# A change to a kernel

A Trainium2 kernel in Tile for eight cores. Each change is traced through the code before it is run; then its result is given, and at the end why.

## The inputs

From the reference program:

~~~python
kernel_name = 'mk_sandwich_d1_jaxref_r4_1c79d3'
~~~

The reference program's inputs, by name, type and shape, before any split over the cores:

~~~text
L0_attn_hidden_states: bfloat16 [4, 1024, 256]
L0_attn_Wq: bfloat16 [256, 256]
L0_attn_Wk: bfloat16 [256, 256]
L0_attn_fc1_w: bfloat16 [16, 1]
L0_attn_fc1_b: bfloat16 [16]
L0_attn_fc2_w: bfloat16 [256, 16]
L0_attn_fc2_b: bfloat16 [256]
L0_ffn_gate_w: bfloat16 [256, 8]
L0_ffn_gate_b: bfloat16 [8]
L0_ffn_w1: bfloat16 [8, 256, 1024]
L0_ffn_b1: bfloat16 [8, 1024]
L0_ffn_w2: bfloat16 [8, 1024, 256]
L0_ffn_b2: bfloat16 [8, 256]
~~~

## The kernel

This version passes the check below.

~~~python
import numpy as np
import ml_dtypes
import concourse.bass as bass
from concourse import mybir
from concourse.libnrt import (
    TRN2_NUM_CORES_PER_NODE,
    PhysicalAddress,
    get_dma_mask_from_physical,
    logical_to_physical_core_id,
)
from concourse.kernels.custom_comms.operand import DstId, remote_transfer
F32 = mybir.dt.float32
F16 = mybir.dt.float16
I32 = mybir.dt.int32
BF = mybir.dt.bfloat16
U32 = mybir.dt.uint32
AF = mybir.ActivationFunctionType
OP = mybir.AluOpType
EPS = 1e-5
NEG = -1e30
def input_shard_spec():
    return {"L0_attn_hidden_states": (("core_a", "core_b"), None, None)}
def _plan(node):
    phys = [logical_to_physical_core_id(lg, node, trn_type="TRN2") for lg in range(TRN2_NUM_CORES_PER_NODE)]
    plan = {}
    for lg, ps in enumerate(phys):
        chip = phys[lg - lg % 8 : lg - lg % 8 + 8]
        masks = [get_dma_mask_from_physical(p, chip[0]) for p in chip]
        plan[ps] = (lg % 8, chip[0], masks[lg % 8], sum(bin(m).count("1") for m in masks))
    return plan
def _tables():
    d = 256
    inv = (np.float32(32.0) ** (-np.arange(0, d, 2, dtype=np.float32) / np.float32(d))).astype(np.float32)
    pos = np.arange(1024, dtype=np.float32)
    ang = (inv[:, None] * pos[None, :]).astype(np.float32)
    return (
        np.cos(ang).astype(ml_dtypes.bfloat16),
        np.sin(ang).astype(ml_dtypes.bfloat16),
    )
def _consts():
    cos, sin = _tables()
    qi, ki = np.meshgrid(np.arange(128), np.arange(128), indexing="ij")
    tri = np.where(ki <= qi, 0.0, NEG)
    dyn = np.zeros((2, 128, 2304), np.float32)
    for c in range(2):
        order = [2 * i + (c if o == 0 else 1 - c) for i in range(4) for o in range(2)]
        for k, t in enumerate((cos, sin)):
            tt = t.astype(np.float32).reshape(128, 8, 128)[:, order]
            dyn[c, :, 256 + 1024 * k : 256 + 1024 * (k + 1)] = tt.reshape(128, 1024)
        dyn[c, :, 0:128] = tri
        dyn[c, :, 128:256] = NEG if c == 0 else 0.0
    dyn = dyn.astype(ml_dtypes.bfloat16)
    mats = np.zeros((128, 384), np.float32)
    mats[:, 0:128] = np.eye(128)
    mats[:, 128:256] = np.triu(np.ones((128, 128)), 1)
    mats[:, 256:384] = 1.0
    mats = mats.astype(ml_dtypes.bfloat16)
    iota = np.broadcast_to(np.arange(1, 513, dtype=np.float16)[None], (128, 512))
    io = np.zeros((128, 16), np.float32)
    io[:, 0:8] = np.arange(8)[None]
    io[:, 8:16] = np.arange(128)[:, None] + 128 * np.arange(8)[None]
    raw = np.concatenate([np.ascontiguousarray(iota).view(np.int16), io.view(np.int16)], axis=1)
    return dyn, mats, np.ascontiguousarray(raw).view(ml_dtypes.bfloat16)
def kernel(tc, ins, outs):
    nc = tc.nc
    x = ins["L0_attn_hidden_states"]
    out = outs[0]
    wq, wk = ins["L0_attn_Wq"], ins["L0_attn_Wk"]
    fc1w, fc1b = ins["L0_attn_fc1_w"], ins["L0_attn_fc1_b"]
    fc2w, fc2b = ins["L0_attn_fc2_w"], ins["L0_attn_fc2_b"]
    gw, gb = ins["L0_ffn_gate_w"], ins["L0_ffn_gate_b"]
    w1, b1, w2, b2 = ins["L0_ffn_w1"], ins["L0_ffn_b1"], ins["L0_ffn_w2"], ins["L0_ffn_b2"]
    ET = mybir.EngineType
    dyn_np, mats_np, raw_np = _consts()
    dyn_d = nc.inline_tensor(dyn_np, name="c_dyn")
    mats_d = nc.inline_tensor(mats_np, name="c_mats")
    raw_d = nc.inline_tensor(raw_np, name="c_raw")
    pid = nc.sync.partition_id()
    c = nc.sync.snap(pid % 2)
    import contextlib
    with contextlib.ExitStack() as es:
        P = es.enter_context(tc.sbuf_pool(name="pers", bufs=1))
        att = contextlib.ExitStack()
        W = att.enter_context(tc.sbuf_pool(name="work", bufs=2))
        def st(shape, dt, name):
            return P.tile(shape, dt, name=name)
        xg4 = [st([128, 2, 2, 256], BF, f"x{h}") for h in range(2)]
        xv = x[0].rearrange("(i two p) d -> two p i d", two=2, p=128)
        for h in range(2):
            for o in range(2):
                src = xv[bass.ds(c, 1)] if o == 0 else xv[bass.ds(1 - c, 1)]
                nc.sync.dma_start(out=xg4[h][:, :, o, :], in_=src[0, :, 2 * h : 2 * h + 2, :])
        def xtile(j):
            return xg4[j // 4][:, (j % 4) // 2, j % 2]
        cst = st([128, 384], BF, "cst")
        nc.scalar.dma_start(out=cst[:], in_=mats_d[:, :])
        ident, UT, ONE = cst[:, 0:128], cst[:, 128:256], cst[:, 256:384]
        wqk = st([128, 2, 2, 256], BF, "wqk")
        nc.scalar.dma_start(out=wqk[:, 0], in_=wk[:, :].rearrange("(h p) d -> p h d", p=128))
        nc.scalar.dma_start(out=wqk[:, 1], in_=wq[:, :].rearrange("(h p) d -> p h d", p=128))
        dyn = st([128, 2304], BF, "dyn")
        nc.sync.dma_start(out=dyn[:], in_=dyn_d[:, :, :][bass.ds(c, 1)][0])
        maskt = dyn[:, 0:256]
        cs = dyn[:, 256:2304].rearrange("p (k j q) -> p k j q", k=2, q=128)
        fw = st([128, 2, 113], BF, "fw")
        nc.gpsimd.memset(fw[:], 0.0)
        fws = st([128, 2, 17], BF, "fws")
        nc.gpsimd.dma_start(out=fws[:, :, 0:16], in_=fc2w[:, :].rearrange("(h p) k -> p h k", p=128))
        nc.gpsimd.dma_start(out=fws[:, :, 16:17], in_=fc2b[:].rearrange("(h p k) -> p h k", p=128, k=1))
        gwt = st([128, 2, 8], BF, "gwt")
        nc.gpsimd.dma_start(out=gwt[:], in_=gw[:, :].rearrange("(h p) e -> p h e", p=128))
        f1 = st([128, 2, 16], BF, "f1")
        nc.gpsimd.dma_start(out=f1[:, 0], in_=fc1w[:, :].rearrange("a b -> b a").partition_broadcast(128))
        nc.gpsimd.dma_start(out=f1[:, 1], in_=fc1b[:].partition_broadcast(128))
        gbt = st([128, 8], BF, "gbt")
        nc.gpsimd.dma_start(out=gbt[:], in_=gb[:].partition_broadcast(128))
        b1r = st([80, 128], BF, "b1r")
        nc.gpsimd.dma_start(out=b1r[0:64], in_=b1[:, :].rearrange("e (f p) -> (e f) p", p=128))
        nc.gpsimd.dma_start(out=b1r[64:80], in_=b2[:, :].rearrange("e (h p) -> (e h) p", p=128))
        w1t = [st([128, 2, 1024], BF, f"w1t{e}") for e in range(8)]
        w2t = [st([128, 8, 256], BF, f"w2t{e}") for e in range(8)]
        raw = st([128, 544], BF, "raw")
        for e in range(8):
            nc.sync.dma_start(out=w1t[e][:], in_=w1[e].rearrange("(h p) f -> p h f", p=128))
            nc.sync.dma_start(out=w2t[e][:], in_=w2[e].rearrange("(f p) d -> p f d", p=128))
            if e == 0:
                nc.sync.dma_start(out=raw[:], in_=raw_d[:, :])
        iota = raw[:, 0:512].bitcast(F16)
        iot = raw[:, 512:544].bitcast(F32)
        io8 = iot[:, 0:8]
        zz = st([128, 512], BF, "zz")
        nc.vector.memset(zz[:], 0.0)
        mhalf = st([128, 8], F32, "mhalf")
        nc.gpsimd.memset(mhalf[:], -0.5)
        H = [st([128, 113], BF, f"H{i}") for i in range(4)]
        for i in range(4):
            nc.vector.memset(H[i][:], 0.0)
            nc.vector.memset(H[i][:, 64:65], 1.0)
            nc.vector.memset(H[i][:, 112:113], 1.0)
        Fm = st([113, 264], BF, "Fm")
        nc.vector.memset(Fm[:], 0.0)
        onesf = st([128, 8], F32, "onesf")
        nc.vector.memset(onesf[:], 1.0)
        epst = st([128, 1], F32, "epst")
        nc.vector.memset(epst[:], EPS)
        every = [st([128, 8, 256], BF, f"every{i}") for i in range(4)]
        for i in range(4):
            nc.vector.memset(every[i][:], 0.0)
        yT = st([128, 2, 1536], BF, "yT")
        yes = [st([128, 2, 512], BF, f"ye{k}") for k in range(2)]
        nc.vector.memset(yes[0][:], 0.0)
        nc.vector.memset(yes[1][:], 0.0)
        def rstd(out_ap, var_ap, n, name, pool):
            t = pool.tile([128, n], F32, name=name + "ln", bufs=4)
            nc.scalar.activation(out=t[:], in_=var_ap, func=AF.Ln, bias=epst[:, 0:1])
            nc.scalar.activation(out=out_ap, in_=t[:], func=AF.Exp, scale=-0.5)
        def junk(n, cols=512):
            for _ in range(n):
                nc.tensor.matmul(jk[:, 0:cols], zz[:, 0:128], zz[:, 0:cols], start=True, stop=True)
        xnT = [st([128, 2, 512], BF, f"xnT{g}") for g in range(2)]
        wT = [st([128, 2, 256], BF, f"wT{k}") for k in range(2)]
        kT = [st([128, 2, 512], BF, f"kT{g}") for g in range(2)]
        qT = [st([128, 2, 256], BF, f"qT{g}") for g in range(2)]
        xoT = [st([128, 2, 256], BF, f"xoT{p}") for p in range(2)]
        rawx = st([128, 4, 8], F32, "rawx")
        nG = st([128, 8], F32, "nG")
        oacc = [st([128, 1], F32, f"oacc{i}") for i in range(4)]
        x1 = [st([128, 256], F32, f"x1{i}") for i in range(4)]
        hib = st([128, 4, 256], BF, "hib")
        c2 = st([128, 4], F32, "c2")
        lg = [st([128, 8], F32, f"lg{i}") for i in range(4)]
        mx = st([128, 4, 8], F32, "mx")
        mi = st([128, 4, 8], U32, "mi")
        b1c = st([128, 80], F32, "b1c")
        b2c = b1c[:, 64:80]
        with tc.psum_pool(name="psA", bufs=2) as PS, tc.manual_schedule(
            engines={ET.PE, ET.Activation, ET.DVE, ET.Pool}
        ):
            nc.scalar.preload_act_table_set("natural_log_exp_and_others")
            jk = PS.tile([128, 512], F32, name="jk", tag="sc")
            junk(5)
            for k in range(2):
                pt = PS.tile([128, 2, 256], BF, name="pt", tag="tp")
                for dh in range(2):
                    for ih in range(2):
                        nc.tensor.transpose(
                            pt[:, ih, dh * 128 : (dh + 1) * 128],
                            wqk[:, k, dh, ih * 128 : (ih + 1) * 128],
                            ident,
                        )
                nc.scalar.copy(out=wT[k][:], in_=pt[:])
            mvs, rs = {}, {}
            def ln1_stats(p):
                mv = W.tile([128, 2, 2], F32, name="l1mv", bufs=4)
                s6 = W.tile([128, 2, 6], F32, name="l1s6", bufs=4)
                for t in range(2):
                    nc.vector.bn_stats(out=s6[:, t], in_=xtile(2 * p + t))
                for t in range(2):
                    nc.vector.bn_aggr(out=mv[:, t], in_=s6[:, t])
                r = W.tile([128, 2], F32, name="l1r", bufs=4)
                rstd(r[:], mv[:, :, 1], 2, "l1", W)
                mvs[p], rs[p] = mv, r
            def ln1_apply(p):
                mv, r = mvs[p], rs[p]
                pt = PS.tile([128, 2, 256], BF, name="ptx", tag="tp")
                for t in range(2):
                    xn = W.tile([128, 256], BF, name="xn", bufs=4)
                    nc.vector.tensor_scalar(
                        out=xn[:], in0=xtile(2 * p + t), scalar1=mv[:, t, 0:1], scalar2=r[:, t : t + 1],
                        op0=OP.subtract, op1=OP.mult,
                    )
                    for h in range(2):
                        nc.tensor.transpose(
                            pt[:, h, t * 128 : (t + 1) * 128], xn[:, h * 128 : (h + 1) * 128], ident
                        )
                nc.scalar.copy(out=xnT[p // 2][:, :, (p % 2) * 256 : (p % 2 + 1) * 256], in_=pt[:])
            kr, qr = {}, {}
            def kproj(g):
                kr[g] = W.tile([128, 2, 512], BF, name="kr")
                for dh in range(2):
                    pk = PS.tile([128, 512], F32, name="pk", tag="pj")
                    for ih in range(2):
                        nc.tensor.matmul(
                            pk[:], wT[0][:, ih, dh * 128 : (dh + 1) * 128], xnT[g][:, ih],
                            start=(ih == 0), stop=(ih == 1),
                        )
                    nc.scalar.copy(out=kr[g][:, dh], in_=pk[:])
            def qproj(g):
                qr[g] = W.tile([128, 2, 256], BF, name="qr")
                pk = PS.tile([128, 2, 256], F32, name="pk", tag="pj")
                for dh in range(2):
                    for ih in range(2):
                        own = xnT[g][:, ih].rearrange("p (i two q) -> p i two q", two=2, q=128)[:, :, 0, :]
                        nc.tensor.matmul(
                            pk[:, dh], wT[1][:, ih, dh * 128 : (dh + 1) * 128], own,
                            start=(ih == 0), stop=(ih == 1),
                        )
                nc.scalar.copy(out=qr[g][:], in_=pk[:])
            def rope(dst, src, cosap, sinap, shape, eng=None):
                eng = eng or nc.vector
                a = W.tile([128] + shape, BF, name="ra", tag="ra%d" % len(shape))
                b = W.tile([128] + shape, BF, name="rb", tag="rb%d" % len(shape))
                eng.tensor_mul(out=a[:], in0=src, in1=cosap)
                eng.tensor_mul(out=b[:], in0=src, in1=sinap)
                eng.tensor_sub(out=dst[:, 0], in0=a[:, 0], in1=b[:, 1])
                eng.tensor_add(out=dst[:, 1], in0=a[:, 1], in1=b[:, 0])
            def krope(g):
                t = [
                    cs[:, k, 4 * g : 4 * g + 4, :].rearrange("p j q -> p (j q)").unsqueeze(1).to_broadcast([128, 2, 512])
                    for k in range(2)
                ]
                rope(kT[g][:], kr[g][:], t[0], t[1], [2, 512])
            def qrope(g, eng=None):
                t = [
                    cs[:, k].rearrange("p (i two) q -> p i two q", two=2)[:, 2 * g : 2 * g + 2, 0, :]
                    .unsqueeze(1).to_broadcast([128, 2, 2, 128])
                    for k in range(2)
                ]
                v = lambda ap: ap.rearrange("p h (i q) -> p h i q", q=128)
                rope(v(qT[g][:]), v(qr[g][:]), t[0], t[1], [2, 2, 128], eng)
            def rawT(p):
                px = PS.tile([128, 2, 256], BF, name="px", tag="pj")
                for t in range(2):
                    for h in range(2):
                        nc.tensor.transpose(
                            px[:, h, t * 128 : (t + 1) * 128], xtile(4 * p + 2 * t)[:, h * 128 : (h + 1) * 128], ident
                        )
                nc.scalar.copy(out=xoT[p][:], in_=px[:])
            junk(3)
            ln1_stats(0)
            rawT(0)
            junk(1)
            ln1_stats(1)
            ln1_apply(0)
            junk(1)
            ln1_stats(2)
            ln1_apply(1)
            rawT(1)
            ln1_stats(3)
            ln1_apply(2)
            kproj(0)
            qproj(0)
            ln1_apply(3)
            def score(i):
                nfull = 256 * i + 256
                ps = PS.tile([128, 1024], F32, name="ps", tag="sc")
                for b0 in range(0, nfull, 512):
                    n = min(512, nfull - b0)
                    last = b0 + n == nfull
                    for dh in range(2):
                        nc.tensor.matmul(
                            ps[:, b0 : b0 + n], qT[i // 2][:, dh, (i % 2) * 128 : (i % 2 + 1) * 128],
                            kT[b0 // 512][:, dh, 0:n], start=(dh == 0), stop=(dh == 1),
                        )
                        if last and dh == 0:
                            nc.tensor.matmul(
                                ps[:, 256 * i : 256 * i + 256], ident, maskt, start=False, stop=False,
                                skip_group_check=True,
                            )
                ex = W.tile([128, 1024], BF, name="ex")
                nc.scalar.activation(
                    out=ex[:, :nfull], in_=ps[:, :nfull], func=AF.Exp, scale=1.0 / 16, accum_out=oacc[i][:]
                )
            krope(0)
            qrope(0)
            junk(1)
            kproj(1)
            qproj(1)
            junk(2)
            nc.gpsimd.tensor_copy(out=fw[:, :, 0:16], in_=fws[:, :, 0:16])
            nc.gpsimd.tensor_copy(out=fw[:, :, 32:48], in_=fws[:, :, 0:16])
            nc.gpsimd.tensor_copy(out=fw[:, :, 96:112], in_=fws[:, :, 0:16])
            nc.gpsimd.tensor_copy(out=fw[:, :, 64:65], in_=fws[:, :, 16:17])
            nc.gpsimd.tensor_copy(out=fw[:, :, 112:113], in_=fws[:, :, 16:17])
            pf = PS.tile([128, 384], BF, name="pf", tag="tp")
            for h in range(2):
                nc.tensor.transpose(pf[0:113, h * 128 : (h + 1) * 128], fw[:, h], ident)
            nc.tensor.transpose(pf[:, 256:336], b1r[:], cst[0:80, 0:80])
            nc.scalar.copy(out=Fm[0:65, 0:256], in_=pf[0:65, 0:256])
            nc.scalar.copy(out=b1c[:], in_=pf[:, 256:336])
            pg0 = PS.tile([128, 64], F32, name="pg0", tag="pj")
            for h in range(2):
                nc.tensor.matmul(pg0[0:113, 0:8], fw[:, h], gwt[:, h], start=(h == 0), stop=(h == 1))
            for h in range(2):
                nc.tensor.matmul(pg0[:, 8:16], ONE, gwt[:, h], start=(h == 0), stop=(h == 1))
            for i in range(4):
                for h in range(2):
                    nc.tensor.matmul(
                        pg0[:, 16 + 8 * i : 24 + 8 * i], xoT[i // 2][:, h, (i % 2) * 128 : (i % 2 + 1) * 128], gwt[:, h],
                        start=(h == 0), stop=(h == 1),
                    )
            nc.scalar.copy(out=Fm[0:65, 256:264], in_=pg0[0:65, 0:8])
            fhi = st([113, 8], BF, "fhi")
            nc.scalar.copy(out=fhi[96:113], in_=pg0[96:113, 0:8])
            krope(1)
            qrope(1)
            score(0)
            score(1)
            nc.vector.tensor_sub(out=Fm[96:113, 256:264], in0=pg0[96:113, 0:8], in1=fhi[96:113])
            nc.scalar.activation(out=nG[:], in_=pg0[:, 8:16], func=AF.Copy, scale=-1.0)
            nc.scalar.copy(out=rawx[:].rearrange("p i e -> p (i e)"), in_=pg0[:, 16:48])
            py = {}
            r2, r3, mva, mvb, lx, ht, pht = {}, {}, {}, {}, {}, {}, {}
            def chain(i):
                def fc_a():
                    ht[i] = W.tile([128, 16], F32, name="ht", bufs=4)
                    nc.vector.scalar_tensor_tensor(
                        out=ht[i][:], in0=f1[:, 0], scalar=oacc[i][:, 0:1], in1=f1[:, 1], op0=OP.mult, op1=OP.add
                    )
                def fc_b():
                    nc.vector.tensor_scalar_max(
                        out=H[i][:, 0:112].rearrange("p (a k) -> p a k", k=16)[:, 0:7:6, :],
                        in0=ht[i][:].unsqueeze(1).to_broadcast([128, 2, 16]), scalar1=0.0,
                    )
                def fc_c():
                    nc.vector.scalar_tensor_tensor(
                        out=H[i][:, 32:48], in0=ht[i][:], scalar=0.0, in1=H[i][:, 0:16], op0=OP.max, op1=OP.subtract
                    )
                    ph = PS.tile([113, 128], BF, name="ph", tag="tp")
                    nc.tensor.transpose(ph[:], H[i][:], ident)
                    pht[i] = ph
                def fc_d():
                    HT = W.tile([113, 128], BF, name="HT")
                    nc.vector.tensor_copy(out=HT[:], in_=pht[i][:])
                    py[i] = PS.tile([128, 264], F32, name="py", tag="tp" if i == 2 else "pj")
                    nc.tensor.matmul(py[i][:], HT[:], Fm[:], start=True, stop=True)
                def y_stats():
                    s6 = W.tile([128, 6], F32, name="s6a", bufs=4)
                    mva[i] = s6, W.tile([128, 2], F32, name="mva", bufs=4)
                    nc.vector.bn_stats(out=s6[:], in_=py[i][:, 0:256])
                def y_aggr():
                    s6, mva[i] = mva[i]
                    nc.vector.bn_aggr(out=mva[i][:], in_=s6[:])
                def y_rstd():
                    ve = W.tile([128, 1], F32, name="ve2", bufs=4)
                    r2[i] = W.tile([128, 1], F32, name="r2", bufs=4)
                    nc.vector.tensor_scalar_add(out=ve[:], in0=mva[i][:, 1:2], scalar1=EPS)
                    nc.gpsimd.tensor_tensor(out=r2[i][:], in0=ve[:], in1=mhalf[:, 0:1], op=OP.pow)
                def x_make():
                    nc.vector.scalar_tensor_tensor(
                        out=x1[i][:], in0=py[i][:, 0:256], scalar=r2[i][:, 0:1], in1=xtile(2 * i),
                        op0=OP.mult, op1=OP.add,
                    )
                def l_make():
                    lx[i] = W.tile([128, 8], F32, name="lx", bufs=4)
                    nc.vector.scalar_tensor_tensor(
                        out=lx[i][:], in0=py[i][:, 256:264], scalar=r2[i][:, 0:1], in1=rawx[:, i],
                        op0=OP.mult, op1=OP.add,
                    )
                def x_stats():
                    s6 = W.tile([128, 6], F32, name="s6b", bufs=4)
                    mvb[i] = s6, W.tile([128, 2], F32, name="mvb", bufs=4)
                    nc.vector.bn_stats(out=s6[:], in_=x1[i][:])
                def x_aggr():
                    s6, mvb[i] = mvb[i]
                    nc.vector.bn_aggr(out=mvb[i][:], in_=s6[:])
                    r3[i] = W.tile([128, 1], F32, name="r3", bufs=4)
                    rstd(r3[i][:], mvb[i][:, 1:2], 1, "l3", W)
                def l_mean():
                    nc.vector.scalar_tensor_tensor(
                        out=lx[i][:], in0=nG[:], scalar=mvb[i][:, 0:1], in1=lx[i][:], op0=OP.mult, op1=OP.add
                    )
                def l_scale():
                    nc.vector.scalar_tensor_tensor(
                        out=lg[i][:], in0=lx[i][:], scalar=r3[i][:, 0:1], in1=gbt[:], op0=OP.mult, op1=OP.add
                    )
                def top_v():
                    nc.vector.max(out=mx[:, i], in_=lg[i][:])
                def top_i():
                    nc.vector.max_index(out=mi[:, i], in_max=mx[:, i], in_values=lg[i][:])
                return [
                    (0.15, 0.13, fc_a), (0.09, 0.13, fc_b), (0.09, 0.4, fc_c), (0.13, 0.45, fc_d),
                    (0.33, 0.13, y_stats), (0.08, 0.13, y_aggr), (0.07, 0.75, y_rstd),
                    (0.40, 0.0, x_make), (0.14, 0.0, l_make), (0.34, 0.13, x_stats),
                    (0.08, 0.13, x_aggr), (0.14, 0.5, l_mean), (0.14, 0.13, l_scale),
                    (0.08, 0.13, top_v), (0.08, 0.0, top_i),
                ]
            def finish(i):
                nm = W.tile([128, 1], F32, name="nm3", bufs=4)
                nc.gpsimd.tensor_scalar(
                    out=c2[:, i : i + 1], in0=mva[i][:, 0:1], scalar1=r2[i][:, 0:1], scalar2=-1.0,
                    op0=OP.mult, op1=OP.mult,
                )
                nc.gpsimd.tensor_scalar(
                    out=nm[:], in0=mvb[i][:, 0:1], scalar1=r3[i][:, 0:1], scalar2=-1.0, op0=OP.mult, op1=OP.mult
                )
                nc.scalar.activation(
                    out=hib[:, i], in_=x1[i][:], func=AF.Identity, scale=r3[i][:, 0:1], bias=nm[:, 0:1]
                )
            score(2)
            score(3)
            chains = [chain(i) for i in range(4)]
            ready = [0.0, 0.5, 1.9, 3.1]
            now = 0.0
            closed = 0
            while any(chains):
                live = [i for i in range(4) if chains[i]]
                i = min(live, key=lambda k: (max(ready[k], now), k))
                cost, wait, step = chains[i].pop(0)
                now = max(ready[i], now) + cost
                ready[i] = now + wait
                step()
                while closed < 4 and not chains[closed]:
                    finish(closed)
                    closed += 1
            jk = PS.tile([128, 512], F32, name="jk", tag="sc")
            junk(18)
        att.close()
        W = es.enter_context(tc.sbuf_pool(name="workB", bufs=2))
        with tc.psum_pool(name="psR", bufs=1) as PS, tc.manual_schedule(
            engines={ET.PE, ET.Activation, ET.DVE, ET.Pool}
        ):
            mif = st([128, 4, 2], F32, "mif")
            nc.vector.tensor_copy(out=mif[:], in_=mi[:, :, 0:2])
            oh = st([128, 2, 4, 8], F32, "oh")
            nc.vector.tensor_tensor(
                out=oh[:], in0=io8.unsqueeze(1).unsqueeze(1).to_broadcast([128, 2, 4, 8]),
                in1=mif[:].rearrange("p i k -> p k i").unsqueeze(3).to_broadcast([128, 2, 4, 8]), op=OP.is_equal,
            )
            mask = st([128, 4, 8], BF, "mask")
            nc.vector.tensor_add(out=mask[:], in0=oh[:, 0], in1=oh[:, 1])
            dd = st([128, 4], F32, "dd")
            nc.vector.tensor_sub(out=dd[:], in0=mx[:, :, 1], in1=mx[:, :, 0])
            ee = st([128, 4, 2], F32, "ee")
            nc.scalar.activation(out=ee[:, :, 1], in_=dd[:], func=AF.Exp)
            nc.scalar.preload_act_table_set("gelu_and_others")
            wt = st([128, 4, 2], F32, "wt")
            r1 = st([128, 4, 8], F32, "r1")
            regs = st([1, 3, 8], I32, "regs")
            if True:
                jk = PS.tile([128, 512], F32, name="jk")
                ptot = PS.tile([128, 8], F32, name="ptot")
                for i in range(4):
                    nc.tensor.matmul(ptot[:], ONE, mask[:, i], start=(i == 0), stop=(i == 3))
                prk = PS.tile([128, 4, 8], F32, name="prk")
                for i in range(4):
                    for j in range(i + 1):
                        nc.tensor.matmul(
                            prk[:, i], UT if j == i else ONE, mask[:, j], start=(j == 0), stop=(j == i)
                        )
                junk(6)
                tot = st([128, 8], F32, "tot")
                nc.vector.tensor_copy(out=tot[:], in_=ptot[:])
                nc.vector.tensor_scalar_max(out=regs[:, 0], in0=tot[0:1], scalar1=1.0)
                rk = st([128, 4, 8], F32, "rk")
                nc.vector.tensor_copy(out=rk[:], in_=prk[:])
                nc.vector.scalar_tensor_tensor(
                    out=r1[:], in0=prk[:], scalar=1.0, in1=mask[:], op0=OP.add, op1=OP.mult
                )
                cum = st([128, 8], F32, "cum")
                nc.vector.tensor_tensor_scan(
                    out=cum[:], data0=onesf[:], data1=tot[:], initial=0.0, op0=OP.mult, op1=OP.add
                )
                fill = st([1, 8], F32, "fill")
                nc.vector.tensor_scalar(
                    out=fill[:], in0=tot[0:1], scalar1=-1.0, scalar2=192.0, op0=OP.mult, op1=OP.add
                )
                nc.vector.tensor_scalar_max(out=regs[:, 2], in0=fill[:], scalar1=1.0)
                base = st([128, 8], F32, "base")
                nc.vector.tensor_sub(out=base[:], in0=cum[:], in1=tot[:])
                nc.vector.tensor_copy(out=regs[:, 1], in_=base[0:1])
            nc.vector.tensor_scalar_add(out=ee[:, :, 0], in0=ee[:, :, 1], scalar1=1.0)
            nc.vector.reciprocal(out=wt[:, :, 0], in_=ee[:, :, 0])
            nc.vector.tensor_mul(out=wt[:, :, 1], in0=wt[:, :, 0], in1=ee[:, :, 1])
        def load8(eng, which, lo, hi, why):
            _, vs = nc.values_load_multi_w_load_instructions(
                regs[0:1, which, :], engines=(eng,), min_val=lo, max_val=hi,
                skip_runtime_bounds_check_because=why,
            )
            return vs
        sh = {}
        for eng, et in ((nc.vector, ET.DVE), (nc.tensor, ET.PE), (nc.scalar, ET.Activation)):
            ns = load8(et, 0, 1, 512, "counts of 512 tokens, clamped to at least 1")
            srs = [eng.shape_register(e) for e in range(8)]
            for g in range(2):
                eng.move_shape(srs[4 * g : 4 * g + 4], [[(1, n)] for n in ns[4 * g : 4 * g + 4]])
            sh[et] = srs
        shV, shP, shA = sh[ET.DVE], sh[ET.PE], sh[ET.Activation]
        PT = st([128, 8, 512], BF, "PT")
        rows = st([128, 2, 512], F16, "rows")
        wrow = st([128, 2, 512], BF, "wrow")
        with tc.psum_pool(name="psB", bufs=2) as PS, tc.manual_schedule(
            engines={ET.PE, ET.Activation, ET.DVE}
        ):
            Pm, xg, hT, py, pg = {}, {}, {}, {}, {}
            def onehot(e):
                Pm[e] = W.tile([128, 4, 512], BF, name="Pm", bufs=3)
                for i in range(4):
                    nc.vector.tensor_scalar(
                        out=Pm[e][:, i].shape_from_register(shV[e]), in0=iota.shape_from_register(shV[e]),
                        scalar1=r1[:, i, e : e + 1], scalar2=None, op0=OP.is_equal,
                    )
            def gather(e, h):
                if h == 0:
                    xg[e] = W.tile([128, 2, 512], BF, name="xg", bufs=3)
                p = PS.tile([128, 512], F32, name="pg", tag="g", bufs=1)
                for i in range(4):
                    nc.tensor.matmul(
                        p[:].shape_from_register(shP[e]), hib[:, i, h * 128 : (h + 1) * 128],
                        Pm[e][:, i].shape_from_register(shP[e]), start=(i == 0), stop=(i == 3),
                    )
                nc.vector.tensor_copy(
                    out=xg[e][:, h].shape_from_register(shV[e]), in_=p[:].shape_from_register(shV[e])
                )
            def ffn1(e, f):
                if f == 0:
                    hT[e] = W.tile([128, 8, 512], BF, name="hT")
                p = PS.tile([128, 512], F32, name="phh", tag="h", bufs=4)
                if e or f > 3:
                    nc.tensor.matmul(
                        p[:].shape_from_register(shJ[e]), zz[:, 0:128], zz[:].shape_from_register(shJ[e]),
                        start=True, stop=True,
                    )
                for h in range(2):
                    nc.tensor.matmul(
                        p[:].shape_from_register(shP[e]), w1t[e][:, h, f * 128 : (f + 1) * 128],
                        xg[e][:, h].shape_from_register(shP[e]), start=(h == 0), stop=(h == 1),
                    )
                nc.scalar.activation(
                    out=hT[e][:, f].shape_from_register(shA[e]), in_=p[:].shape_from_register(shA[e]),
                    func=AF.Gelu, bias=b1c[:, e * 8 + f : e * 8 + f + 1],
                )
            def ffn2(e, f):
                if f == 0:
                    py[e] = [PS.tile([128, 512], F32, name="pyy", tag="y", bufs=3) for _ in range(2)]
                for h in range(2):
                    nc.tensor.matmul(
                        py[e][h][:].shape_from_register(shP[e]), w2t[e][:, f, h * 128 : (h + 1) * 128],
                        hT[e][:, f].shape_from_register(shP[e]), start=(f == 0), stop=(f == 7),
                    )
            def store(e):
                ye = yes[e % 2]
                for h in range(2):
                    nc.vector.tensor_scalar_add(
                        out=ye[:, h].shape_from_register(shV[e]), in0=py[e][h][:].shape_from_register(shV[e]),
                        scalar1=b2c[:, e * 2 + h : e * 2 + h + 1],
                    )
                nc.vector.tensor_copy(out=yT[:, :, bass.ds(bases[e], 512)], in_=ye[:])
            ab = {}
            def scatter_eq(q):
                ab[q] = W.tile([128, 2, 512], BF, name="ab", bufs=8)
                nc.vector.tensor_scalar(
                    out=ab[q][:], in0=rows[:], scalar1=iot[:, 8 + q : 9 + q], scalar2=None, op0=OP.is_equal
                )
                eng = nc.vector if q > 5 else nc.gpsimd
                eng.tensor_mul(out=ab[q][:], in0=ab[q][:], in1=wrow[:])
            def scatter_add(q):
                nc.vector.tensor_add(out=PT[:, q], in0=ab[q][:, 0], in1=ab[q][:, 1])
            onehot(0)
            onehot(1)
            for h in range(2):
                gather(0, h)
            sr = st([128, 4, 8], F32, "sr")
            nc.vector.tensor_add(out=sr[:], in0=rk[:], in1=base[:].unsqueeze(1).to_broadcast([128, 4, 8]))
            sk = st([128, 2, 4, 8], F32, "sk")
            nc.vector.tensor_mul(
                out=sk[:], in0=oh[:], in1=sr[:].unsqueeze(1).to_broadcast([128, 2, 4, 8])
            )
            s16 = st([128, 2, 4], F32, "s16")
            nc.vector.tensor_reduce(out=s16[:], in_=sk[:], axis=mybir.AxisListType.X, op=OP.add)
            s16h = st([128, 2, 4], F16, "s16h")
            nc.vector.tensor_copy(out=s16h[:], in_=s16[:])
            wth = st([128, 2, 4], BF, "wth")
            nc.vector.tensor_copy(out=wth[:], in_=wt[:].rearrange("p i k -> p k i"))
            bases = load8(ET.DVE, 1, 0, 1024, "a sum of counts of at most 1024 picks")
            shJ = [nc.tensor.shape_register(8 + e) for e in range(8)]
            def spread(n):
                src, dst = ((s16h, rows), (wth, wrow))[n // 2]
                k = n % 2
                p = PS.tile([128, 512], F32, name="phh", tag="h", bufs=4)
                for i in range(4):
                    nc.tensor.matmul(
                        p[:, i * 128 : (i + 1) * 128], src[:, k, i : i + 1].to_broadcast([128, 128]),
                        ident, start=True, stop=True,
                    )
                nc.scalar.copy(out=dst[:, k], in_=p[:])
            LAG = 3
            for t in range(64 + LAG):
                e, f = divmod(t, 8)
                if t == 4:
                    ns = load8(ET.PE, 2, 1, 192, "192 less a count, clamped to at least 1")
                    for g in range(2):
                        nc.tensor.move_shape(shJ[4 * g : 4 * g + 4], [[(1, n)] for n in ns[4 * g : 4 * g + 4]])
                if t < 64:
                    ffn1(e, f)
                if t >= LAG:
                    ffn2(*divmod(t - LAG, 8))
                if e == 0 and f in (0, 2):
                    gather(1, f // 2)
                if e == 0 and f in (5, 7):
                    gather(2, f // 6)
                if e > 0 and f in (0, 3) and e + 2 < 8:
                    gather(e + 2, f // 3)
                if e == 0 and f in (1, 3, 4, 6):
                    spread((1, 3, 4, 6).index(f))
                if f == 2 and e == 0:
                    onehot(2)
                if f == LAG - 1 and e > 0:
                    store(e - 1)
                if f == 5 and e + 3 < 8:
                    onehot(e + 3)
                if f in (4, 6) and 1 <= e < 5:
                    scatter_eq(2 * e + f // 2 - 4)
                if f in (3, 5, 7) and 5 <= e < 8 and 3 * e - 15 + f // 2 - 1 < 8:
                    scatter_add(3 * e - 15 + f // 2 - 1)
        yq = st([128, 8, 256], BF, "yq")
        fin = [st([128, 256], BF, f"fin{i}") for i in range(4)]
        x1t = [st([128, 256], F32, f"x1t{i}") for i in range(4)]
        with tc.psum_pool(name="psC", bufs=2) as PS, tc.manual_schedule(
            engines={ET.PE, ET.Activation, ET.DVE, ET.Pool}
        ):
            for q in range(8):
                pq = PS.tile([128, 256], BF, name="pq", bufs=4)
                for h in range(2):
                    nc.tensor.transpose(pq[:, h * 128 : (h + 1) * 128], yT[:, h, q * 128 : (q + 1) * 128], ident)
                if q % 2:
                    nc.scalar.copy(out=yq[:, q], in_=pq[:])
                else:
                    nc.vector.tensor_copy(out=yq[:, q], in_=pq[:])
            po, mv4, r4, nm4 = {}, {}, {}, {}
            for i in range(4):
                nc.gpsimd.tensor_scalar_add(out=x1t[i][:], in0=x1[i][:], scalar1=c2[:, i : i + 1])
            def combine(i):
                po[i] = PS.tile([128, 256], F32, name="po", bufs=4)
                for q in range(8):
                    nc.tensor.matmul(
                        po[i][:], PT[:, q, i * 128 : (i + 1) * 128], yq[:, q], start=(q == 0), stop=(q == 7)
                    )
            def last1(i):
                s6 = W.tile([128, 6], F32, name="s64", bufs=4)
                mv4[i] = W.tile([128, 2], F32, name="mv4", bufs=4)
                r4[i] = W.tile([128, 1], F32, name="r4", bufs=4)
                nc.vector.bn_stats(out=s6[:], in_=po[i][:])
                nc.vector.bn_aggr(out=mv4[i][:], in_=s6[:])
                rstd(r4[i][:], mv4[i][:, 1:2], 1, "l4", W)
            def last2(i):
                nm4[i] = W.tile([128, 1], F32, name="nm4", bufs=4)
                nc.vector.tensor_scalar(
                    out=nm4[i][:], in0=mv4[i][:, 0:1], scalar1=r4[i][:, 0:1], scalar2=-1.0, op0=OP.mult, op1=OP.mult
                )
                z = W.tile([128, 256], F32, name="z")
                nc.vector.scalar_tensor_tensor(
                    out=z[:], in0=po[i][:], scalar=r4[i][:, 0:1], in1=x1t[i][:], op0=OP.mult, op1=OP.add
                )
                nc.scalar.activation(out=fin[i][:], in_=z[:], func=AF.Identity, bias=nm4[i][:, 0:1])
            nc.scalar.preload_act_table_set("natural_log_exp_and_others")
            combine(0)
            last1(0)
            for i in range(1, 4):
                combine(i)
                last1(i)
                last2(i - 1)
            last2(3)
        ov = out[:, :, :].rearrange("b (i two p) d -> two i p b d", two=2, p=128)
        with tc.collective(
            replica_groups=[list(range(8))], shared_outs=[t[:] for t in every], sems=4
        ) as cc:
            for arm in tc.SwitchCoreId([ET.Pool], n=128 if _plan(0) == _plan(1) else 512):
                rank, to, mask, total = _plan(arm.node_id_4 & 1)[arm.pa.phys]
                pa = PhysicalAddress.from_phys(to)
                for i in range(4):
                    cc.remote_dma_fused(
                        [
                            remote_transfer(
                                dst_ids=[DstId(rid=pa.rid, pnc=pa.pnc)], dma_engine_mask=mask,
                                remote_sem=cc.sems[i].sem, src=fin[i][:], dst=every[i][:, rank],
                            )
                        ]
                    )
                if rank == 0:
                    for i in range(4):
                        cc.wait_inc(cc.sems[i], total, acquire=[every[i][:]])
            for i in range(4):
                ev = every[i][:].rearrange("p (b two) d -> p two b d", two=2)
                for two in range(2):
                    (nc.sync if two == 0 else nc.scalar).dma_start(out=ov[two, i], in_=ev[:, two])
~~~

## The check

Each version is built for the chip and then run in the instruction-level simulator with its race detector on. The run must end, and the outputs must be finite and agree with the reference within bounds. A version can fail by a data race, a semaphore race, a deadlock, NaN or inf, wrong values, a read of memory that it has not written, or a refusal by the build. The simulator fills memory that was never written with NaN and refuses most reads of bytes that still belong to an earlier tile. Tile gives a tile its slot at its first write; tiles of one tag take their slots in the order in which the code first writes them, while other ready work may be reordered; a deadlock over slots is found when the kernel is built. The race detector takes semaphore waits and drains, with what follows from them, as order. Queue order serves between TensorE's matmuls and transposes, except in the row-tile case below; on another engine it does not order a compute instruction's write after an earlier compute instruction's read, whatever the distance. It also counts as data races, when nothing orders them, two engines on one PSUM bank and 32-partition quadrant, reads included; two matmuls from different row tiles of one tiling mode into one bank and quadrant; and two Pool instructions in which different Q7 cores both read or both write the same 16 partitions, the cores being counted from each operand's start partition. A wait on an engine's compute instruction covers its earlier compute instructions. Most reads of SBUF or PSUM bytes last written under another tensor's name are refused, padding included.

## Change 1, to the kernel above

~~~diff
--- before.py
+++ after.py
@@ -144,8 +144,6 @@
         epst = st([128, 1], F32, "epst")
         nc.vector.memset(epst[:], EPS)
         every = [st([128, 8, 256], BF, f"every{i}") for i in range(4)]
-        for i in range(4):
-            nc.vector.memset(every[i][:], 0.0)
         yT = st([128, 2, 1536], BF, "yT")
         yes = [st([128, 2, 512], BF, f"ye{k}") for k in range(2)]
         nc.vector.memset(yes[0][:], 0.0)
~~~

### Trace

1. The diff has one hunk. It deletes `for i in range(4):` and `nc.vector.memset(every[i][:], 0.0)`. The four tiles `every0` to `every3` remain: `[128, 8, 256]` bf16, 4096 bytes per partition each, in pool `pers` with bufs=1. No semaphore, PSUM bank, tag, shape or index changes. Four DVE instructions go, between the `epst` memset and the `yes` memsets.

2. Neighbours of the removed block. `nc.vector.memset(epst[:], EPS)` and `nc.vector.memset(yes[0][:], 0.0)` write other tiles and read nothing from `every`. Their consumers, `rstd` and `store`, still follow their own writes. DVE only loses work ahead of `ln1_stats(0)`. This closes on those lines.

3. Waits that went with the block. The memsets ordered the local zero fill before anything that touched `every`: the collective through `shared_outs=[t[:] for t in every]`, and then the output DMAs. Could removal leave an arriving remote write unordered? Removing a local writer removes a write-after-write pair and adds no access, so no new race arises here.

4. Remaining writers of `every`. No compute instruction names it as an output. The only write left is `dst=every[i][:, rank]` in `remote_transfer`, with source `fin[i][:]`, shape `[128, 256]`, matching one slot of `[128, 8, 256]`.

5. Where those writes land. `_plan` returns `(lg % 8, chip[0], masks[lg % 8], ...)`, so `to` is `chip[0]` for each of the eight cores. `pa = PhysicalAddress.from_phys(to)` gives one destination, `DstId(rid=pa.rid, pnc=pa.pnc)`. With rank 0, slot 0 of core 0's `every[i]` is written; with rank 3, slot 3 of core 0; with rank 7, slot 7 of core 0. No transfer names core 1 to core 7 as destination.

6. Core 0 traced. For i = 0 to 3, eight ranks write slots 0 to 7, so all 8·256 columns on 128 partitions arrive. `cc.wait_inc(cc.sems[i], total, acquire=[every[i][:]])` waits for `total`, the sum of mask bits over the eight senders. The Trainium skill's DMA page says that a completion count stands for landed data only when full; `total` is the full count over the eight masks. The following read `ev = every[i][:].rearrange(...)` covers exactly the written bytes. Core 0 needs no zero fill, and its values are unchanged.

7. Do the other cores read `every`? The wait is under `if rank == 0:`, but the next loop is outside both that test and the `SwitchCoreId` arm: `for i in range(4):` with `dma_start(out=ov[two, i], in_=ev[:, two])`. It is issued on sync for two = 0 and on scalar for two = 1, on every core.

8. Core 1, i = 0, two = 0: the DMA reads `every0` at slots 0, 2, 4 and 6, 256 columns each, on 128 partitions. Before the change those bytes held zeros from the memset. Now the local program never writes them, and by step 5 no peer does either. The same holds for two = 1 with slots 1, 3, 5 and 7, for middle trip i = 2, and for i = 3. Cores 2 to 7 repeat it.

9. Could some other line initialise the bytes? `shared_outs` declares the tiles to the collective; no printed line fills them. `pers` is the outermost pool, has one slot per name and stays open to the end, so no tile of `work` or `workB` supplies legitimate data under the name `every`. The bytes are never written, or at worst carry another tensor's name. Either way the read is of a kind that the check refuses.

10. Could the fault be hidden because only core 0 holds the assembled result? The old zeros on cores 1 to 7 suggest that their outputs are not what is compared. The check still counts a read of unwritten memory as a failure in itself, and the read happens before any comparison. If it were let through, NaN would be copied into the DRAM outputs of those cores.

11. Weighing. Space, legality of operands, semaphore counts and core 0's values are unaffected. One fault is certain on every schedule: seven cores store `every` tiles that nothing wrote. The read of unwritten memory comes first, with NaN in an output as the consequence behind it. The forecast is a refused read of never-written memory at the final stores.

Verdict before the run: it reads memory that it has not written, or goes out of bounds (chance of passing: 8 in 100).

### Result

The version read memory that it had not written, or went out of bounds.

~~~text
concourse.bass_interp.WorkerFailure: Worker process crashed during simulation: 2 (exit code 1), 5 (exit code 1)
Worker 2 raised RuntimeError: Attempt to read data for sbuf tensor every0_190 (id: 43) accessed memory that's uninitialized
(The other workers' errors are in this exception's `raised`, and on stderr.)
~~~

## Trying a fix

Steps 7 to 9 found it: worker 2 dies reading `every0_190` as uninitialized, and worker 5 crashed too, because only rank 0 receives sends while every core runs the stores. A repair can keep cores without arrivals from reading `every`; storing inside the `rank == 0` arm does so without any zero fill.

~~~diff
--- before.py
+++ after.py
@@ -709,6 +709,6 @@
                     for i in range(4):
                         cc.wait_inc(cc.sems[i], total, acquire=[every[i][:]])
-            for i in range(4):
-                ev = every[i][:].rearrange("p (b two) d -> p two b d", two=2)
-                for two in range(2):
-                    (nc.sync if two == 0 else nc.scalar).dma_start(out=ov[two, i], in_=ev[:, two])
+                    for i in range(4):
+                        ev = every[i][:].rearrange("p (b two) d -> p two b d", two=2)
+                        for two in range(2):
+                            nc.gpsimd.dma_start(out=ov[two, i], in_=ev[:, two])
~~~

Only rank 0 now reads `every`, and each read follows that arm's declared count over all slots. The stores move to the Pool queue because the switch names only `ET.Pool`; the sends precede them there, so waiting holds back no send. The new risk is that cores 1 to 7 leave `out` unwritten, which matters if their outputs are also tested for being finite, and that plain DMAs inside the arm may be refused. The first risk weighs most. Chance of passing: 66 in 100.

The patched version passed the check.

The pass confirms that keeping the stores inside the `rank == 0` arm removes the unwritten reads, and that plain DMAs on the Pool queue are accepted there; the patched version was not run on a chip. It cures the fault with no zero fill. It gives up the split of the stores over sync and scalar, and any output from cores 1 to 7. A switch that also names those two engines might keep the split; that is untried.

## Why change 1 failed

The deciding rule comes from the check: a `dma_start` read of SBUF bytes that the core's program and its peers never wrote fails, whether or not the value is used. Before the change, the deleted memsets gave those bytes their only defined value on the seven cores that receive nothing.

On a chip, the seven cores would store leftover SBUF contents in place of zeros (not run). No order, address or count is wrong, and core 0's result does not depend on the fill, so likely only the checker objects, provided that core 0's output is the one used.

The trace in hindsight. The forecast was right, and steps 5, 7 and 8 decided it. The message bears out step 11: the refused read is what the run reports. It also settles step 9's doubt, since the wording is "uninitialized" and another tensor's name is not mentioned. Step 10's suggestion that the outputs of cores 1 to 7 are not compared remains an inference, as no printed line of the check states it. It fits the pass of the patched version, in which those cores store nothing to `out`. Step 6 says that `cc.wait_inc` waits; the call only declares the count and executes no wait itself, and core 0's later reads of the buffers in `acquire=` wait for it. The step's conclusion that core 0 needs no zero fill holds; the patched version keeps that declaration and moves the reads into the same arm.

To carry over. When an initialising memset of a collective's destination is removed, list for each core who writes the buffer and who reads it: a send to one core leaves the same tile unwritten on the others, while a store outside the rank test still reads it there.
